# A change to a kernel

A Trainium2 kernel in Tile for eight cores. Each change is traced through the code before it is run; then its result is given, and at the end why.

## The inputs

From the reference program:

~~~python
kernel_name = 'mk_perceiver_d1_seqx_r2_476550'
~~~

The reference program's inputs, by name, type and shape, before any split over the cores:

~~~text
x: bfloat16 [1, 512, 512]
ctx_1024: bfloat16 [1, 8192, 512]
L0_xattn_in_proj_weight: bfloat16 [1536, 512]
L0_xattn_in_proj_bias: bfloat16 [1536]
L0_xattn_out_proj_weight: bfloat16 [512, 512]
L0_xattn_out_proj_bias: bfloat16 [512]
L0_attn_in_proj_weight: bfloat16 [1536, 512]
L0_attn_in_proj_bias: bfloat16 [1536]
L0_attn_out_proj_weight: bfloat16 [512, 512]
L0_attn_out_proj_bias: bfloat16 [512]
L0_ffn_W_gate: bfloat16 [512, 8]
L0_ffn_W_in: bfloat16 [8, 512, 2048]
L0_ffn_b_in: bfloat16 [8, 2048]
L0_ffn_W_out: bfloat16 [8, 2048, 512]
L0_ffn_b_out: bfloat16 [8, 512]
~~~

## The kernel

This version passes the check below. Parts that the changes do not touch are left out, as marked.

~~~python
from concourse import mybir
import concourse.bass as bass
F32 = mybir.dt.float32
BF = mybir.dt.bfloat16
I32 = mybir.dt.int32
U32 = mybir.dt.uint32
AF = mybir.ActivationFunctionType
OP = mybir.AluOpType
AX = mybir.AxisListType
ET = mybir.EngineType
PSUM = bass.MemoryType.PSUM
GROUPS = [list(range(8))]
SCALE = 1.0 / float(32.0 ** 0.5)
EPS = 1e-5
BIG = 4096.0
def input_shard_spec():
    return {}
def kernel(tc, ins, outs):
    nc = tc.nc
    V, A, G, T, S = nc.vector, nc.scalar, nc.gpsimd, nc.tensor, nc.sync
# ... lines 21 to 23 left out
    x_in = ins["x"][0]
    with (
        tc.tile_pool(name="cst", bufs=1) as cst,
        tc.tile_pool(name="wk", bufs=2) as wk,
        tc.tile_pool(name="ps", bufs=1, space=PSUM) as ps,
    ):
        def psS():
            return ps.tile([128, 3, 512], F32, tag="S", name="S", bufs=2)
        def psM():
            return ps.tile([128, 512], F32, tag="M", name="M", bufs=1)
        def psMb():
            return ps.tile([128, 8, 128], BF, tag="M", name="Mb", bufs=1)
        def psA():
            return ps.tile([128, 512], F32, tag="acc", name="acc", bufs=1)
        iotaJ = cst.tile([128, 128], F32, name="iotaJ")
        G.iota(iotaJ[:], [[1, 128]], base=0, channel_multiplier=0, allow_small_or_imprecise_dtypes=True)
        iotaP = cst.tile([128, 1], F32, name="iotaP")
        G.iota(iotaP[:], [[0, 1]], base=0, channel_multiplier=1, allow_small_or_imprecise_dtypes=True)
        mhalf = cst.tile([128, 1], F32, name="mhalf")
        G.memset(mhalf[:], -0.5)
        onesb = cst.tile([128, 128], BF, name="onesb")
# ... lines 45 to 53 stand in the diff
        WvT = cst.tile([128, 4, 512], BF, name="WvT")
        cT = cst.tile([128, 4, 1024], BF, name="cT")
        bqk = cst.tile([128, 2, 4], BF, name="bqk")
        bv_bc = cst.tile([128, 512], BF, name="bv_bc")
        with tc.manual_schedule(engines={ET.SP, ET.Activation}):
            S.dma_start_transpose(WkT[:, :, 0:128], xw[512:640, :])
            A.dma_start(out=xs[:, 0], in_=x_in[0:128, :])
            S.dma_start_transpose(WqT[:, :, 0:128], xw[0:128, :])
            A.dma_start(out=xs[:, 1], in_=x_in[128:256, :])
            pid_s = S.partition_id()
            S.dma_start_transpose(cT[:, :, 0:512], ctx[bass.ds(pid_s * 1024, 512), :])
            A.dma_start(out=bqk[:], in_=xbias[0:1024].rearrange("(s c p) -> p s c", p=128, s=2), allow_slow_non_contiguous=True)
            S.dma_start_transpose(cT[:, :, 512:1024], ctx[bass.ds(pid_s * 1024 + 512, 512), :])
            A.dma_start(out=xs[:, 2:4], in_=x_in[256:512, :].rearrange("(t p) e -> p t e", p=128))
            A.dma_start(out=bv_bc[:], in_=xbias[1024:1536].unsqueeze(0).to_broadcast([128, 512]))
            dmy = cst.tile([1, 1], F32, name="dmy")
            A.activation(dmy[:], onesb[0:1, 0:1], AF.Exp)
            S.dma_start_transpose(WvT[:], xw[1024:1536, :])
            S.dma_start_transpose(WkT[:, :, 128:512], xw[640:1024, :])
            S.dma_start_transpose(WqT[:, :, 128:512], xw[128:512, :])
            Wo2Tr = cst.tile([128, 4, 64], BF, name="Wo2Tr")
            S.dma_start_transpose(Wo2Tr[:], ins["L0_attn_out_proj_weight"][bass.ds(pid_s * 64, 64), :])
            xT = wk.tile([128, 4, 512], BF, name="xT", tag="bigB", bufs=1)
# ... lines 77 to 82 stand in the diff
            bv2 = cst.tile([128, 4], BF, name="bv2")
            for j in range(4):
                S.dma_start(out=Wv2[32 * j:32 * j + 32, :], in_=aw[j])
            bo_col = cst.tile([128, 4], BF, name="bo_col")
            S.dma_start(out=bo_col[:], in_=ins["L0_xattn_out_proj_bias"].rearrange("(c p) -> p c", p=128), allow_slow_non_contiguous=True)
            Won = wk.tile([128, 4, 512], BF, name="Won", tag="bigA", bufs=1)
            S.dma_start(out=Won[:], in_=ins["L0_xattn_out_proj_weight"].rearrange("(c p) h -> p c h", p=128))
            for j in range(4):
                S.dma_start(out=bv2[32 * j:32 * j + 32, :], in_=ab[j], allow_slow_non_contiguous=True)
            Wo2n = wk.tile([128, 4, 512], BF, name="Wo2n", bufs=1)
            S.dma_start(out=Wo2n[:], in_=ins["L0_attn_out_proj_weight"].rearrange("(c p) v -> p c v", p=128))
            bo2_col = cst.tile([128, 4], BF, name="bo2_col")
            S.dma_start(out=bo2_col[:], in_=ins["L0_attn_out_proj_bias"].rearrange("(c p) -> p c", p=128), allow_slow_non_contiguous=True)
            bo2r = cst.tile([1, 64], BF, name="bo2r")
            S.dma_start(out=bo2r[:], in_=ins["L0_attn_out_proj_bias"][bass.ds(pid_s * 64, 64)].unsqueeze(0))
            bo_row = cst.tile([1, 512], BF, name="bo_row")
            S.dma_start(out=bo_row[:], in_=ins["L0_xattn_out_proj_bias"][:].unsqueeze(0))
            Wg = cst.tile([128, 4, 8], BF, name="Wg")
            S.dma_start(out=Wg[:], in_=ins["L0_ffn_W_gate"].rearrange("(c p) e -> p c e", p=128))
            rowb = cst.tile([1, 512], BF, name="rowb")
            S.dma_start(out=rowb[:], in_=ins["L0_ffn_b_out"][bass.ds(pid_s, 1), :])
            b_in = cst.tile([1, 2048], BF, name="b_in")
            S.dma_start(out=b_in[:], in_=ins["L0_ffn_b_in"][bass.ds(pid_s, 1), :])
            Win = cst.tile([128, 4, 2048], BF, name="Win")
            S.dma_start(out=Win[:], in_=ins["L0_ffn_W_in"][bass.ds(pid_s, 1)].rearrange("o (c p) m -> p (o c) m", p=128))
            Wout = cst.tile([128, 16, 512], BF, name="Wout")
            S.dma_start(out=Wout[:], in_=ins["L0_ffn_W_out"][bass.ds(pid_s, 1)].rearrange("o (m p) d -> p (o m) d", p=128))
        pid_v = V.partition_id()
        def rsqrt(var, n):
            v = wk.tile([128, n], F32, name="rs_v", tag=f"rs_v{n}")
            V.tensor_scalar(v[:], var, EPS, None, OP.add)
            yi = wk.tile([128, n], I32, name="rs_i", tag=f"rs_i{n}")
            V.tensor_scalar(yi[:], v[:].bitcast(I32), -0.5, float(0x5F3759DF), OP.mult, OP.add)
            y = yi[:].bitcast(F32)
            for _ in range(2):
                t = wk.tile([128, n], F32, name="rs_t", tag=f"rs_t{n}")
                if n == 1:
                    V.scalar_tensor_tensor(t[:], y, v[:], y, OP.mult, OP.mult)
                else:
                    V.tensor_tensor(t[:], y, y, OP.mult)
                    V.tensor_tensor(t[:], t[:], v[:], OP.mult)
                V.tensor_scalar(t[:], t[:], -0.5, 1.5, OP.mult, OP.add)
                y2 = wk.tile([128, n], F32, name="rs_y", tag=f"rs_y{n}", bufs=3)
                V.tensor_tensor(y2[:], y, t[:], OP.mult)
                y = y2[:]
            return y
        def layernorm(dst, src, pool=False):
            st = wk.tile([128, 6], F32, name="bn_s", bufs=4)
            V.bn_stats(st[:], src)
            mv = wk.tile([128, 2], F32, name="bn_m", bufs=4)
            V.bn_aggr(mv[:], st[:])
            if pool:
                ve = wk.tile([128, 1], F32, name="bn_e", bufs=4)
                V.tensor_scalar(ve[:], mv[:, 1:2], EPS, None, OP.add)
                rt = wk.tile([128, 1], F32, name="bn_r", bufs=4)
                G.tensor_tensor(rt[:], ve[:], mhalf[:], OP.pow)
                r = rt[:]
            else:
                r = rsqrt(mv[:, 1:2], 1)
            V.tensor_scalar(dst, src, mv[:, 0:1], r, OP.subtract, OP.mult)
        def transpose4(src, name, eng=None):
            pt = psMb()
            for c in range(4):
                T.transpose(pt[:, c], src[:, c * 128:(c + 1) * 128], ident[:])
            dst = wk.tile([128, 4, 128], BF, name=name)
            V.tensor_copy(dst[:], pt[:, 0:4])
            return dst
        xnT = cst.tile([128, 4, 512], BF, name="xnT")
        KT = cst.tile([128, 4, 1024], BF, name="KT")
        QT = cst.tile([128, 4, 512], BF, name="QT")
        xn = {}
        def ln_x(t):
            xn[t] = wk.tile([128, 512], BF, name="xn", bufs=4)
            layernorm(xn[t][:], xs[:, t], pool=True)
        def tr_x(t):
            pt = psMb()
            for c in range(4):
                T.transpose(pt[:, c], xn[t][:, c * 128:(c + 1) * 128], ident[:])
            V.tensor_copy(xnT[:, :, t * 128:(t + 1) * 128], pt[:, 0:4])
        def k_proj(g, n):
# ... lines 163 to 174 stand in the diff
        def v_proj(g, n):
            m = psM()
            for k in range(4):
                kt = n * 4 + k
                for c in range(4):
# ... lines 180 to 187 stand in the diff
        def emit_qk(u):
            s = psS()
            n = len(units[u])
            for kt in range(4):
                for b, (qb, g, hf, j) in enumerate(units[u]):
                    k0 = (hf * 4 + kt) * 128
                    T.matmul(s[:, b, kt * 128:(kt + 1) * 128], lhsT=KT[32 * j:32 * j + 32, g, k0:k0 + 128],
                             rhs=QT[32 * j:32 * j + 32, g, qb * 128:(qb + 1) * 128], start=True, stop=True)
            p = wk.tile([128, 3, 512], BF, name="P", bufs=4)
            last_exp[0] = A.activation(p[:, 0:n], s[:, 0:n], AF.Exp, scale=SCALE)
            return p
        def emit_av(p, b, bank):
            qb, g, hf, j = bank
            if hf == 0 and j == 0:
                accs[qb, g] = psA()
            ac = accs[qb, g]
            for kt in range(4):
                T.matmul(ac[:, j * 33:(j + 1) * 33], lhsT=p[:, b, kt * 128:(kt + 1) * 128], rhs=Vaug[:, hf * 4 + kt, 4 * g + j, :],
# ... lines 206 to 228 stand in the diff
                V.bn_stats(st[:], Wv2[:, c])
# ... lines 230 to 236 stand in the diff
                for c in range(4):
                    T.matmul(m[:, ec * 64:(ec + 1) * 64], lhsT=Wv2[:, c, ec * 128:(ec + 1) * 128], rhs=Wo2Tr[:, c, :], start=(c == 0), stop=(c == 3))
            for c in range(4):
# ... lines 240 to 246 stand in the diff
                for c in range(4):
# ... lines 248 to 263 stand in the diff
            V.tensor_copy(f[:], ps_ap[0])
            V.tensor_tensor(f[:], f[:], ps_ap[1], OP.add)
            V.tensor_copy(dst[0], f[:])
            V.tensor_tensor(dst[1], f[:], dst[0], OP.subtract)
        def gate1():
            m = psM()
            for c in range(4):
                T.matmul(m[:, 0:8], lhsT=onesb[:], rhs=Wg[:, c, :], start=(c == 0), stop=(c == 3))
            mean = wk.tile([128, 8], F32, name="wgm", bufs=1)
            V.tensor_scalar(mean[:], m[:, 0:8], 1.0 / 512, None, OP.mult)
            f = wk.tile([128, 4, 8], F32, name="wgf", bufs=1)
            V.tensor_tensor(f[:], Wg[:], mean[:].unsqueeze(1).to_broadcast([128, 4, 8]), OP.subtract)
            V.tensor_copy(GX[:, :, 0:8], f[:])
            V.tensor_tensor(GX[:, :, 8:16], f[:], GX[:, :, 0:8], OP.subtract)
        def gate2():
            m = psM()
            for vc in range(4):
                for c in range(4):
                    T.matmul(m[:, vc * 16:(vc + 1) * 16], lhsT=Wo2n[:, c, vc * 128:(vc + 1) * 128], rhs=GX[:, c, 0:16], start=(c == 0), stop=(c == 3))
            mv = m[:, 0:64].rearrange("p (v e) -> p v e", e=16)
            hilo((TH[:, :, 0:8], TH[:, :, 8:16]), (mv[:, :, 0:8], mv[:, :, 8:16]), [128, 4, 8], "thf")
        def gate3():
            m = psM()
# ... lines 287 to 289 left out
            for c in range(4):
                T.matmul(m[:, 64:80], lhsT=bv2[:, c:c + 1].to_broadcast([128, 128]), rhs=TH[:, c, :], start=(c == 0), stop=False)
            for c in range(4):
                T.matmul(m[:, 64:80], lhsT=bo2_col[:, c:c + 1].to_broadcast([128, 128]), rhs=GX[:, c, 0:16], start=False, stop=(c == 3))
            mv = m[:, 0:64].rearrange("p (v e) -> p v e", e=16)
            hilo((GX[:, :, 16:24], GX[:, :, 24:32]), (mv[:, :, 0:8], mv[:, :, 8:16]), [128, 4, 8], "gxf")
            V.tensor_copy(bcw[:], m[:, 64:72])
            V.tensor_tensor(bcw[:], bcw[:], m[:, 72:80], OP.add)
        def gate4():
            m = psM()
# ... lines 300 to 434 stand in the diff
            qa = 2 * sb
            big = psS()
            for i in range(2):
                for k in range(4):
                    mt = i * 4 + k
                    T.matmul(big[:, i, k * 128:(k + 1) * 128], lhsT=b_in[0:1, mt * 128:(mt + 1) * 128], rhs=onesb[0:1, :], start=(k == 0), stop=False, skip_group_check=True)
            T.matmul(big[:, 2], lhsT=onesb[0:1, :], rhs=rowb[:], start=True, stop=False)
            yield "bias"
# ... lines 443 to 449 stand in the diff
            yield "gather"
            h = wk.tile([128, 16, 128], BF, name="h", tag="bigB", bufs=1)
            def win(g):
                i = g % 2
                for k in range(4):
                    mt = g * 4 + k
                    if g >= 2:
                        T.matmul(big[:, i, k * 128:(k + 1) * 128], lhsT=b_in[0:1, mt * 128:(mt + 1) * 128], rhs=onesb[0:1, :], start=(k == 0), stop=False, skip_group_check=True)
                    for c in range(4):
                        T.matmul(big[:, i, k * 128:(k + 1) * 128], lhsT=Win[:, c, mt * 128:(mt + 1) * 128], rhs=xg[:, c, :], start=False, stop=(c == 3), skip_group_check=True)
                A.activation(h[:, g * 4:g * 4 + 4].rearrange("p k j -> p (k j)"), big[:, i], AF.Gelu)
            def wout(g):
                for k in range(4):
                    mt = g * 4 + k
                    T.matmul(big[:, 2], lhsT=h[:, mt, :], rhs=Wout[:, mt, :], start=False, stop=(mt == 15))
            win(0)
            yield "w0"
            win(1)
            yield "w1"
            wout(0)
            yield "o0"
            win(2)
            yield "w2"
            wout(1)
            yield "o1"
            win(3)
            yield "w3"
            wout(2)
            wout(3)
            yp = wk.tile([128, 512], BF, name="yp")
            A.copy(yp[:, 0:256], big[:, 2, 0:256])
            V.tensor_copy(yp[:, 256:512], big[:, 2, 256:512])
# ... lines 482 to 497 stand in the diff
                T.transpose(pt[:, e], sw[:, e], ident[:])
            st = wk.tile([128, 8, 128], BF, name="st")
            A.copy(st[:, 0:4], pt[:, 0:4])
            V.tensor_copy(st[:, 4:8], pt[:, 4:8])
            selT[qb] = st
        def final(qb, m):
# ... lines 504 to 510 stand in the diff
        def at(step, fn, *args):
# ... lines 512 to 549 stand in the diff
        bo_f = cst.tile([128, 4], F32, name="bo_f")
        ident = cst.tile([128, 128], BF, name="ident")
        tri = cst.tile([128, 128], BF, name="tri")
        with tc.manual_schedule(engines={ET.PE, ET.DVE, ET.Activation, ET.Pool}):
            if True:
                V.tensor_scalar(ident[:], iotaJ[:], iotaP[:], None, OP.is_equal)
                V.tensor_scalar(tri[:], iotaJ[:], iotaP[:], None, OP.is_gt)
                wrm = psA()
                for i in range(40):
                    T.matmul(wrm[:, 0:128], lhsT=onesb[:], rhs=onesb[:], start=True, stop=True)
# ... lines 560 to 562 left out
                def ln_stats(t):
                    st = wk.tile([128, 6], F32, name="bn_s", bufs=4)
                    V.bn_stats(st[:], xs[:, t])
                    mv = wk.tile([128, 2], F32, name="bn_m", bufs=4)
                    V.bn_aggr(mv[:], st[:])
                    ve = wk.tile([128, 1], F32, name="bn_e", bufs=4)
                    V.tensor_scalar(ve[:], mv[:, 1:2], EPS, None, OP.add)
                    rt = wk.tile([128, 1], F32, name="bn_r", bufs=4)
                    G.tensor_tensor(rt[:], ve[:], mhalf[:], OP.pow)
                    rr.append((mv, rt))
                def ln_app(t):
                    V.tensor_scalar(xn[t][:], xs[:, t], rr[t][0][:, 0:1], rr[t][1][:], OP.subtract, OP.mult)
                ln_stats(0)
                ln_stats(1)
                V.tensor_copy(bqf[:], bqk[:])
                ln_app(0)
                ln_app(1)
                for t in range(2):
                    pt = ps.tile([128, 8, 128], BF, tag="M" if t == 0 else "acc", name="Mb", bufs=1)
                    for c in range(4):
                        T.transpose(pt[:, c], xn[t][:, c * 128:(c + 1) * 128], ident[:])
                    V.tensor_copy(xnT[:, :, t * 128:(t + 1) * 128], pt[:, 0:4])
                s0 = psS()
                for c in range(4):
                    T.matmul(s0[:, 0, 0:256], lhsT=WqT[:, c, 0:128], rhs=xnT[:, c, 0:256], start=(c == 0), stop=(c == 3))
                V.tensor_scalar(QT[:, 0, 0:256], s0[:, 0, 0:256], bqf[:, 0, 0:1], None, OP.add)
                for n in range(2):
                    for c in range(4):
                        last_pro[0] = T.matmul(s0[:, 1 + n], lhsT=WkT[:, c, 0:128], rhs=cT[:, c, n * 512:(n + 1) * 512], start=(c == 0), stop=(c == 3))
                    if n == 0:
                        A.activation(KT[:, 0, 0:256], s0[:, 1, 0:256], AF.Identity, bias=bqf[:, 1, 0:1])
                        V.tensor_scalar(KT[:, 0, 256:512], s0[:, 1, 256:512], bqf[:, 1, 0:1], None, OP.add)
                        ptile0 = emit_qk(0)
                    else:
                        V.tensor_scalar(KT[:, 0, 512:1024], s0[:, 2], bqf[:, 1, 0:1], None, OP.add)
                ln_stats(2)
                ln_stats(3)
                ln_app(2)
                ln_app(3)
            if True:
# ... lines 603 to 609 stand in the diff
                        ptile[u] = emit_qk(u)
                    rest = []
                    if u >= 2:
                        todo = list(enumerate(units[u - 2]))
                        while todo:
                            b, bank = todo.pop(0)
                            if emit_av(ptile[u - 2], b, bank):
                                break
                        rest = todo
                    for fn, args in fill.get(u, []):
                        fn(*args)
                    due = [c for c in chains if c[2] is not None and u >= c[0]]
                    due = [c for c in due if c[3]] or due
                    if due and u not in fill:
# ... lines 624 to 668 stand in the diff
            pt = ps.tile([128, 8, 128], BF, tag="acc", name="Mb", bufs=1)
            sel_tr(2, sw2, pt)
            pt = ps.tile([128, 8, 128], BF, tag="M", name="Mb", bufs=1)
            sel_tr(3, sw3, pt)
            final(2, psA()[:])
            final(3, psM()[:])
~~~

## The check

Each version is built for the chip and then run in the instruction-level simulator with its race detector on. The run must end, and the outputs must be finite and agree with the reference within bounds. A version can fail by a data race, a semaphore race, a deadlock, NaN or inf, wrong values, a read of memory that it has not written, or a refusal by the build. The simulator fills memory that was never written with NaN and refuses most reads of bytes that still belong to an earlier tile. Tile gives a tile its slot at its first write; tiles of one tag take their slots in the order in which the code first writes them, while other ready work may be reordered; a deadlock over slots is found when the kernel is built.

## Change 1, to the kernel above

~~~diff
--- before.py
+++ after.py
@@ -45,9 +45,10 @@
         V.memset(onesb[:], 1.0)
         Vaug = cst.tile([128, 8, 16, 33], BF, name="Vaug")
         G.memset(Vaug[:, :, :, 32:33], 1.0)
-        pay = [cst.tile([128, 532], BF, name=f"pay{q}") for q in range(4)]
-        for q in range(4):
-            G.memset(pay[q][:, 528:532], 0.0)
+        payA = cst.tile([128, 3, 528], BF, name="payA")
+        pay3 = cst.tile([128, 532], BF, name="pay3")
+        G.memset(pay3[:, 528:532], 0.0)
+        pay = [payA[:, 0], payA[:, 1], payA[:, 2], pay3[:]]
         xs = cst.tile([128, 4, 512], BF, name="xs")
         WkT = cst.tile([128, 4, 512], BF, name="WkT")
         WqT = cst.tile([128, 4, 512], BF, name="WqT")
@@ -77,6 +78,9 @@
             S.dma_start_transpose(xT[:], x_in[:, :])
             WoT = cst.tile([128, 4, 512], BF, name="WoT")
             S.dma_start_transpose(WoT[:], ins["L0_xattn_out_proj_weight"][:, :])
+            xs48 = cst.tile([48, 512], BF, name="xs48")
+            for t in range(3):
+                S.dma_start(out=xs48[16 * t:16 * t + 16, :], in_=x_in[bass.ds(pid_s * 16 + 128 * t, 16), :])
             Wv2 = cst.tile([128, 4, 512], BF, name="Wv2")
             aw = ins["L0_attn_in_proj_weight"].rearrange("(c j t d) e -> t j d c e", t=3, d=32, j=4)[2]
             ab = ins["L0_attn_in_proj_bias"].rearrange("(c j t d) -> t j d c", t=3, d=32, j=4)[2]
@@ -163,12 +167,13 @@
             m = psM()
             for c in range(4):
                 T.matmul(m[:], lhsT=WkT[:, c, g * 128:(g + 1) * 128], rhs=cT[:, c, n * 512:(n + 1) * 512], start=(c == 0), stop=(c == 3))
-            V.tensor_scalar(KT[:, g, n * 512:(n + 1) * 512], m[:], bqk[:, 1, g:g + 1], None, OP.add)
-        def q_proj(g, p):
-            m = psM()
-            for c in range(4):
-                T.matmul(m[:, 0:256], lhsT=WqT[:, c, g * 128:(g + 1) * 128], rhs=xnT[:, c, p * 256:(p + 1) * 256], start=(c == 0), stop=(c == 3))
-            V.tensor_scalar(QT[:, g, p * 256:(p + 1) * 256], m[:, 0:256], bqk[:, 0, g:g + 1], None, OP.add)
+            V.tensor_scalar(KT[:, g, n * 512:(n + 1) * 512], m[:], bqf[:, 1, g:g + 1], None, OP.add)
+        def q_proj(g, q0, q1):
+            m = psM()
+            n = (q1 - q0) * 128
+            for c in range(4):
+                T.matmul(m[:, 0:n], lhsT=WqT[:, c, g * 128:(g + 1) * 128], rhs=xnT[:, c, q0 * 128:q1 * 128], start=(c == 0), stop=(c == 3))
+            V.tensor_scalar(QT[:, g, q0 * 128:q1 * 128], m[:, 0:n], bqf[:, 0, g:g + 1], None, OP.add)
         last_pro = [None]
         def after(ins, prev, why):
             tc.add_manual_dep(ins.ins, prev.ins.name, mybir.DependencyInfo(mybir.DependencyClass.NoSync, mybir.DependencyReason.DATA), reason=why)
@@ -180,8 +185,8 @@
                     mm = T.matmul(m[:, k * 128:(k + 1) * 128], lhsT=cT[:, c, kt * 128:(kt + 1) * 128], rhs=WvT[:, c, g * 128:(g + 1) * 128], start=(c == 0), stop=(c == 3))
             V.tensor_tensor(Vaug[:, n * 4:n * 4 + 4, 4 * g:4 * g + 4, 0:32], m[:].rearrange("p (k h d) -> p k h d", d=32, h=4),
                             bv_bc[:, g * 128:(g + 1) * 128].rearrange("p (h d) -> p h d", d=32).unsqueeze(1).to_broadcast([128, 4, 4, 32]), OP.add)
-        banks = [(qb, g, hf, j) for g in range(4) for qb in (0, 1) for hf in range(2) for j in range(4)]
-        banks += [(qb, g, hf, j) for qb in (2, 3) for g in range(4) for hf in range(2) for j in range(4)]
+        banks = [(qb, g, hf, j) for g in range(4) for qb in (0, 1, 2) for hf in range(2) for j in range(4)]
+        banks += [(qb, g, hf, j) for qb in (3,) for g in range(4) for hf in range(2) for j in range(4)]
         units = [banks[i:i + 3] for i in range(0, 128, 3)]
         accs = {}
         last_exp = [None]
@@ -206,23 +211,34 @@
                          start=(hf == 0 and kt == 0), stop=(hf == 1 and kt == 3), skip_group_check=True)
             if hf == 1 and j == 3:
                 av = ac[:, 0:132].rearrange("p (h d) -> p h d", d=33)
-                V.tensor_copy(pay[qb][:, g * 128:(g + 1) * 128].rearrange("p (h d) -> p h d", d=32), av[:, :, 0:32])
-                V.tensor_copy(pay[qb][:, 512 + 4 * g:516 + 4 * g], av[:, :, 32])
-                if g == 3:
-                    gather_partials(qb)
+                ev = (lambda o, i: A.copy(o, i)) if (qb == 3 and g == 3) else (lambda o, i: V.tensor_copy(o, i))
+                ev(pay[qb][:, g * 128:(g + 1) * 128].rearrange("p (h d) -> p h d", d=32), av[:, :, 0:32])
+                ev(pay[qb][:, 512 + 4 * g:516 + 4 * g], av[:, :, 32])
+                if g == 3 and qb == 2:
+                    reduce_own()
+                if g == 3 and qb == 3:
+                    gather_partials(3)
                 return True
             return False
         parts = {}
+        own = cst.tile([48, 528], BF, name="own")
+        def exchange(out, src, **pat):
+            with tc.collective(replica_groups=GROUPS, shared_outs=[out], sems=1) as cc:
+                (r,) = cc.sems
+                n = cc.remote_dma_broadcast_einops(out, src, remote_sem=r, **pat)
+                cc.wait_inc(r, n, acquire=[out])
+        own8 = cst.tile([48, 8, 528], BF, name="own8")
+        def reduce_own():
+            exchange(own8[:], payA[:], rearrange="R (S a) t f -> S (t a) R f")
         def gather_partials(qb):
             every = wk.tile([128, 8, 532], BF, name="parts", tag="parts", bufs=3)
-            with tc.collective(replica_groups=GROUPS, shared_outs=[every[:]], sems=1) as cc:
-                (r,) = cc.sems
-                n = cc.remote_dma_broadcast_einops(every[:], pay[qb][:], remote_sem=r, repeat="R p f -> S p R f")
-                cc.wait_inc(r, n, acquire=[every[:]])
+            exchange(every[:], pay3[:], repeat="R p f -> S p R f")
             parts[qb] = every
-        payW = cst.tile([128, 9, 64], BF, name="payW")
+        payW = cst.tile([128, 6, 64], BF, name="payW")
+        payB = cst.tile([128, 3, 64], BF, name="payB")
+        base48 = cst.tile([48, 8, 64], BF, name="base48")
         WcTr = cst.tile([128, 4, 64], BF, name="WcTr")
-        allW = cst.tile([128, 8, 9, 64], BF, name="allW")
+        allW = cst.tile([128, 8, 6, 64], BF, name="allW")
         def center_v(c):
             if True:
                 st = wk.tile([128, 6], F32, name="bn_s", bufs=4)
@@ -230,7 +246,6 @@
                 mv = wk.tile([128, 2], F32, name="bn_m", bufs=4)
                 V.bn_aggr(mv[:], st[:])
                 V.tensor_scalar(Wv2[:, c], Wv2[:, c], mv[:, 0:1], None, OP.subtract)
-                G.tensor_scalar(xT[:, c], xT[:, c], bo_f[:, c:c + 1], None, OP.add)
         def w_comb():
             m = psM()
             for ec in range(4):
@@ -240,7 +255,7 @@
                 T.matmul(m[:, 256:320], lhsT=bv2[:, c:c + 1].to_broadcast([128, 128]), rhs=Wo2Tr[:, c, :], start=(c == 0), stop=False)
             T.matmul(m[:, 256:320], lhsT=onesb[0:1, :], rhs=bo2r[:], start=False, stop=True)
             V.tensor_copy(WcTr[:], m[:, 0:256].rearrange("p (c f) -> p c f", f=64))
-            V.tensor_copy(payW[:, 8], m[:, 256:320])
+            V.tensor_copy(payW[:, 5], m[:, 256:320])
         def g_comb():
             m = psM()
             for hc in range(4):
@@ -248,16 +263,19 @@
                     T.matmul(m[:, hc * 64:(hc + 1) * 64], lhsT=Won[:, c, hc * 128:(hc + 1) * 128], rhs=WcTr[:, c, :], start=(c == 0), stop=(c == 3))
             for t in range(4):
                 for c in range(4):
-                    T.matmul(m[:, 256 + t * 64:256 + (t + 1) * 64], lhsT=xT[:, c, t * 128:(t + 1) * 128], rhs=WcTr[:, c, :], start=(c == 0), stop=(c == 3))
-            V.tensor_copy(payW[:, 0:8], m[:].rearrange("p (c f) -> p c f", f=64))
-            with tc.collective(replica_groups=GROUPS, shared_outs=[allW[:]], sems=1) as cc:
-                (r,) = cc.sems
-                n = cc.remote_dma_broadcast_einops(allW[:], payW[:], remote_sem=r, repeat="R p a f -> S p R a f")
-                cc.wait_inc(r, n, acquire=[allW[:]])
+                    T.matmul(m[:, 256 + t * 64:256 + (t + 1) * 64], lhsT=xT[:, c, t * 128:(t + 1) * 128], rhs=WcTr[:, c, :], start=(c == 0), stop=False)
+                for c in range(4):
+                    T.matmul(m[:, 256 + t * 64:256 + (t + 1) * 64], lhsT=bo_col[:, c:c + 1].to_broadcast([128, 128]), rhs=WcTr[:, c, :], start=False, stop=(c == 3))
+            V.tensor_copy(payW[:, 0:4], m[:, 0:256].rearrange("p (c f) -> p c f", f=64))
+            V.tensor_copy(payB[:], m[:, 256:448].rearrange("p (c f) -> p c f", f=64))
+            V.tensor_copy(payW[:, 4], m[:, 448:512])
+            exchange(allW[:], payW[:], repeat="R p a f -> S p R a f")
+            exchange(base48[:], payB[:], rearrange="R (S a) t f -> S (t a) R f")
         GX = cst.tile([128, 4, 32], BF, name="GX")
         TH = cst.tile([128, 4, 16], BF, name="TH")
         GO = cst.tile([128, 4, 32], BF, name="GO")
-        lgx = cst.tile([128, 4, 2, 8], F32, name="lgx")
+        lgx = cst.tile([128, 2, 2, 8], F32, name="lgx")
+        x48T = cst.tile([128, 4, 48], BF, name="x48T")
         bcw = cst.tile([128, 8], F32, name="bcw")
         def hilo(dst, ps_ap, shape, name):
             f = wk.tile(shape, F32, name=name, bufs=1)
@@ -300,135 +318,179 @@
             for hc in range(4):
                 for c in range(4):
                     T.matmul(m[:, hc * 32:(hc + 1) * 32], lhsT=Won[:, c, hc * 128:(hc + 1) * 128], rhs=GX[:, c, :], start=(c == 0), stop=(c == 3))
-            for t in range(4):
-                for c in range(4):
-                    T.matmul(m[:, 128 + t * 32:128 + (t + 1) * 32], lhsT=xT[:, c, t * 128:(t + 1) * 128], rhs=GX[:, c, :], start=(c == 0), stop=(c == 3))
+            for t in range(2):
+                n = 48 if t == 0 else 128
+                for c in range(4):
+                    T.matmul(m[0:n, 128 + t * 32:128 + (t + 1) * 32], lhsT=x48T[:, c, :] if t == 0 else xT[:, c, 384:512], rhs=GX[:, c, :], start=(c == 0), stop=False)
+                for c in range(4):
+                    T.matmul(m[0:n, 128 + t * 32:128 + (t + 1) * 32], lhsT=bo_col[:, c:c + 1].to_broadcast([128, n]), rhs=GX[:, c, :], start=False, stop=(c == 3))
             gv = m[:, 0:128].rearrange("p (h k i e) -> p h k i e", h=4, k=2, i=2)
             gd = GO[:].rearrange("p h (k i e) -> p h k i e", k=2, i=2)
             for k in range(2):
                 hilo((gd[:, :, k, 0, :], gd[:, :, k, 1, :]), (gv[:, :, k, 0, :], gv[:, :, k, 1, :]), [128, 4, 8], f"gof{k}")
-            xv = m[:, 128:256].rearrange("p (t k i e) -> p t k i e", t=4, k=2, i=2)
-            for k in range(2):
-                V.tensor_copy(lgx[:, :, k, :], xv[:, :, k, 0, :])
-                V.tensor_tensor(lgx[:, :, k, :], lgx[:, :, k, :], xv[:, :, k, 1, :], OP.add)
-            V.tensor_tensor(lgx[:, :, 0, :], lgx[:, :, 0, :], bcw[:].unsqueeze(1).to_broadcast([128, 4, 8]), OP.add)
-        x2 = cst.tile([128, 4, 512], F32, name="x2")
-        x2n = cst.tile([128, 4, 512], BF, name="x2n")
+            for t in range(2):
+                n = 48 if t == 0 else 128
+                xv = m[0:n, 128 + t * 32:160 + t * 32].rearrange("p (k i e) -> p k i e", k=2, i=2)
+                V.tensor_copy(lgx[0:n, t], xv[:, :, 0, :])
+                V.tensor_tensor(lgx[0:n, t], lgx[0:n, t], xv[:, :, 1, :], OP.add)
+                V.tensor_tensor(lgx[0:n, t, 0, :], lgx[0:n, t, 0, :], bcw[0:n], OP.add)
+        def x48_tr():
+            pt = psMb()
+            for c in range(4):
+                T.transpose(pt[:, c, 0:48], xs48[:, c * 128:(c + 1) * 128], ident[0:48, 0:48])
+            V.tensor_copy(x48T[:], pt[:, 0:4, 0:48])
+        payX = cst.tile([48, 1560], BF, name="payX")
+        allX = cst.tile([128, 3, 1560], BF, name="allX")
+        x2_3 = cst.tile([128, 512], F32, name="x2_3")
+        x2n_3 = cst.tile([128, 512], BF, name="x2n_3")
+        mask_3 = cst.tile([128, 8], BF, name="mask_3")
+        comb_3 = cst.tile([128, 8], F32, name="comb_3")
+        allX2 = allX[:, :, 512:1536].bitcast(F32)
+        allC = allX[:, :, 1544:1560].bitcast(F32)
+        x2 = [allX2[:, 0], allX2[:, 1], allX2[:, 2], x2_3[:]]
+        x2n = [allX[:, t, 0:512] for t in range(3)] + [x2n_3[:]]
+        mask = [allX[:, t, 1536:1544] for t in range(3)] + [mask_3[:]]
+        comb = [allC[:, 0], allC[:, 1], allC[:, 2], comb_3[:]]
         posm = cst.tile([128, 4, 8], F32, name="posm")
-        comb = cst.tile([128, 4, 8], F32, name="comb")
-        mask = cst.tile([128, 4, 8], BF, name="mask")
         sel = cst.tile([128, 4, 128], BF, name="sel")
-        def rs(var, pool):
-            if not pool:
-                return rsqrt(var, 1)
-            ve = wk.tile([128, 1], F32, name="bn_e", bufs=4)
+        def rs(var):
+            n = var.shape[0]
+            ve = wk.tile([n, 1], F32, name=f"bn_e{n}", bufs=4)
             V.tensor_scalar(ve[:], var, EPS, None, OP.add)
-            rt = wk.tile([128, 1], F32, name="bn_r", bufs=4)
-            G.tensor_tensor(rt[:], ve[:], mhalf[:], OP.pow)
+            rt = wk.tile([n, 1], F32, name=f"bn_r{n}", bufs=4)
+            G.tensor_tensor(rt[:], ve[:], mhalf[0:n], OP.pow)
             return rt[:]
         def stats(src):
-            st = wk.tile([128, 6], F32, name="bn_s", bufs=4)
+            n = src.shape[0]
+            st = wk.tile([n, 6], F32, name=f"bn_s{n}", bufs=4)
             V.bn_stats(st[:], src)
-            mv = wk.tile([128, 2], F32, name="bn_m", bufs=4)
+            mv = wk.tile([n, 2], F32, name=f"bn_m{n}", bufs=4)
             V.bn_aggr(mv[:], st[:])
             return mv
-        def chain(qb, tail=False):
+        def x1_mm(xps, n, oT, res):
+            T.matmul(xps, lhsT=onesb[0:1, 0:n], rhs=bo_row[:], start=True, stop=False)
+            T.matmul(xps, lhsT=ident[0:n, 0:n], rhs=res, start=False, stop=False)
+            for c in range(4):
+                T.matmul(xps, lhsT=oT[:, c, :], rhs=WoT[:, c, :], start=False, stop=(c == 3))
+        def u_mm(m, n, oT, base):
+            T.matmul(m, lhsT=ident[0:n, 0:n], rhs=base, start=True, stop=False)
+            for c in range(4):
+                T.matmul(m, lhsT=oT[:, c, :], rhs=allW[:, :, c, :], start=False, stop=(c == 3))
+        def g_mm(g, n, oT):
+            for c in range(4):
+                T.matmul(g[0:n, 0:32], lhsT=oT[:, c, :], rhs=GO[:, c, :], start=(c == 0), stop=(c == 3))
+        def mk_x1b(x1b, xps, n):
+            V.tensor_tensor(x1b.rearrange("p (r f) -> p r f", f=64), xps.rearrange("p (r f) -> p r f", f=64), allW[0:n, :, 5, :], OP.add)
+        def logits(g, n, lx, r1, mdst):
+            gv = g[0:n, 0:32].rearrange("p (k i e) -> p k i e", k=2, i=2)
+            ab = wk.tile([n, 2, 8], F32, name=f"ab{n}", bufs=1)
+            V.tensor_tensor(ab[:], gv[:, :, 0, :], lx, OP.add)
+            V.tensor_tensor(ab[:], ab[:], gv[:, :, 1, :], OP.add)
+            lg = wk.tile([n, 8], F32, name=f"lg{n}", bufs=1)
+            V.scalar_tensor_tensor(lg[:], ab[:, 1, :], r1, ab[:, 0, :], OP.mult, OP.add)
+            mx = wk.tile([n, 8], F32, name=f"mx{n}", bufs=1)
+            V.max(mx[:], lg[:])
+            V.tensor_scalar(mdst, lg[:], mx[:, 1:2], None, OP.is_ge)
+            return lg, mx
+        def weights(lg, mx, r2, msk, cdst, n):
+            sm = wk.tile([n, 1], F32, name=f"sm{n}", bufs=1)
+            V.tensor_tensor(sm[:], mx[:, 0:1], mx[:, 1:2], OP.add)
+            ar = wk.tile([n, 8], F32, name=f"ar{n}", bufs=1)
+            V.tensor_scalar(ar[:], lg[:], 2.0, sm[:], OP.mult, OP.subtract)
+            V.tensor_scalar(ar[:], ar[:], r2, 0.5, OP.mult, OP.mult)
+            th = wk.tile([n, 8], F32, name=f"th{n}", bufs=1)
+            A.activation(th[:], ar[:], AF.Tanh)
+            V.tensor_scalar(th[:], th[:], 0.5, 0.5, OP.mult, OP.add)
+            V.tensor_tensor(cdst, th[:], msk, OP.mult)
+        def positions(qbs):
+            p = psA()
+            off = wk.tile([128, len(qbs), 8], F32, name=f"off{len(qbs)}", bufs=1)
+            for i, qb in enumerate(qbs):
+                second = qb % 2 == 1
+                T.matmul(p[:, i * 8:i * 8 + 8], lhsT=tri[:], rhs=mask[qb], start=True, stop=not second)
+                if second:
+                    T.matmul(p[:, i * 8:i * 8 + 8], lhsT=onesb[:], rhs=mask[qb - 1], start=False, stop=True)
+                V.tensor_scalar(off[:, i], mask[qb], -BIG, BIG, OP.mult, OP.add)
+            V.tensor_tensor(posm[:, qbs[0]:qbs[0] + len(qbs)], p[:, 0:8 * len(qbs)].rearrange("p (i e) -> p i e", e=8), off[:], OP.add)
+            for qb in qbs:
+                V.tensor_scalar(sel[:, qb], iotaJ[:], posm[:, qb, bass.ds(pid_v, 1)], None, OP.is_equal)
+        def chain_own():
+            n = 48
+            ov = wk.tile([48, 528], F32, name="ov", bufs=1)
+            V.tensor_reduce(ov[:], own8[:].rearrange("p r f -> p f r"), AX.X, OP.add)
+            rl = wk.tile([48, 16], F32, name="rl48", bufs=1)
+            V.reciprocal(rl[:], ov[:, 512:528])
+            on = wk.tile([48, 512], BF, name="on", bufs=1)
+            V.tensor_tensor(on[:].rearrange("p (h d) -> p h d", d=32), ov[:, 0:512].rearrange("p (h d) -> p h d", d=32), rl[:].unsqueeze(2).to_broadcast([48, 16, 32]), OP.mult)
+            yield 3
+            pt = psMb()
+            for c in range(4):
+                T.transpose(pt[:, c, 0:48], on[:, c * 128:(c + 1) * 128], ident[0:48, 0:48])
+            oT = wk.tile([128, 4, 48], BF, name="oT48", bufs=1)
+            V.tensor_copy(oT[:], pt[:, 0:4, 0:48])
+            yield 1
+            m = psM()
+            xps = m[0:48, :]
+            x1_mm(xps, 48, oT, xs48[:])
+            mv = stats(xps)
+            r1 = rs(mv[:, 1:2])
+            x1b = wk.tile([48, 512], F32, name="x1b48", bufs=1)
+            mk_x1b(x1b[:], xps, 48)
+            yield 1
+            m = psM()
+            u_mm(m[0:48, :], 48, oT, base48[:])
+            x2o = payX[:, 512:1536].bitcast(F32)
+            V.scalar_tensor_tensor(x2o, m[0:48, :], r1, x1b[:], OP.mult, OP.add)
+            mv2 = stats(x2o)
+            yield 1
+            g = psM()
+            g_mm(g, 48, oT)
+            r2 = rs(mv2[:, 1:2])
+            mo = payX[:, 1536:1544]
+            lg, mx = logits(g, 48, lgx[0:48, 0], r1, mo)
+            V.tensor_scalar(payX[:, 0:512], x2o, mv2[:, 0:1], r2, OP.subtract, OP.mult)
+            weights(lg, mx, r2, mo, payX[:, 1544:1560].bitcast(F32), 48)
+            exchange(allX[:], payX[:], repeat="R (t a) f -> S (R a) t f", sizes={"t": 3})
+        def chain3():
+            qb = 3
             pt = parts[qb]
-            ls = wk.tile([128, 16], F32, name="ls")
+            ls = wk.tile([128, 16], F32, name="ls", bufs=1)
             V.tensor_reduce(ls[:], pt[:, :, 512:528].rearrange("p r h -> p h r"), AX.X, OP.add)
-            rl = wk.tile([128, 16], F32, name="rl")
+            rl = wk.tile([128, 16], F32, name="rl", bufs=1)
             V.reciprocal(rl[:], ls[:])
             rh = wk.tile([128, 512], BF, name="rh", bufs=1)
             V.tensor_copy(rh[:].rearrange("p (h d) -> p h d", d=32), rl[:].unsqueeze(2).to_broadcast([128, 16, 32]))
-            yield 2
-            if tail:
-                big = psS()
-                lps, sps, xps = big[:, 0], big[:, 1], big[:, 2]
-            else:
-                lps = psM()[:]
-            for c in range(4):
-                T.matmul(lps[:, c * 128:(c + 1) * 128], lhsT=rh[:, c * 128:(c + 1) * 128], rhs=ident[:], start=True, stop=True)
-            lb = wk.tile([128, 512], F32, name="lb", bufs=1)
-            if tail:
-                A.copy(lb[:], lps)
-            else:
-                V.tensor_copy(lb[:], lps)
-                yield 1
-                sps = psM()[:]
+            big = psS()
+            lps, sps, xps = big[:, 0], big[:, 1], big[:, 2]
             for c in range(4):
                 for r in range(8):
                     T.matmul(sps[:, c * 128:(c + 1) * 128], lhsT=pt[:, r, c * 128:(c + 1) * 128], rhs=ident[:], start=(r == 0), stop=(r == 7))
                 if c == 1:
-                    yield "hold"
-            oT = wk.tile([128, 4, 128], BF, name="oT")
+                    for cc in range(4):
+                        T.matmul(lps[:, cc * 128:(cc + 1) * 128], lhsT=rh[:, cc * 128:(cc + 1) * 128], rhs=ident[:], start=True, stop=True)
+            lb = wk.tile([128, 512], F32, name="lb", bufs=1)
+            A.copy(lb[:], lps)
+            oT = wk.tile([128, 4, 128], BF, name="oT", bufs=1)
             V.tensor_tensor(oT[:].rearrange("p c q -> p (c q)"), sps, lb[:], OP.mult)
-            yield 1
-            if not tail:
-                xps = psM()[:]
-            T.matmul(xps, lhsT=onesb[0:1, :], rhs=bo_row[:], start=True, stop=False)
-            T.matmul(xps, lhsT=ident[:], rhs=xs[:, qb], start=False, stop=False)
-            for c in range(4):
-                T.matmul(xps, lhsT=oT[:, c, :], rhs=WoT[:, c, :], start=False, stop=(c == 3))
+            yield "o"
+            x1_mm(xps, 128, oT, xs[:, qb])
             mv = stats(xps)
+            r1 = rs(mv[:, 1:2])
+            m = psM()
+            u_mm(m[:], 128, oT, allW[:, :, 4, :])
+            g = psA()
+            g_mm(g, 128, oT)
             x1b = wk.tile([128, 512], F32, name="x1b", bufs=1)
-            def mk_x1b():
-                V.tensor_tensor(x1b[:].rearrange("p (r f) -> p r f", f=64), xps.rearrange("p (r f) -> p r f", f=64), allW[:, :, 8, :], OP.add)
-            if not tail:
-                mk_x1b()
-            r1 = rs(mv[:, 1:2], tail)
-            if not tail:
-                yield 1
-            m = psM()
-            T.matmul(m[:], lhsT=ident[:], rhs=allW[:, :, 4 + qb, :], start=True, stop=False)
-            for c in range(4):
-                T.matmul(m[:], lhsT=oT[:, c, :], rhs=allW[:, :, c, :], start=False, stop=(c == 3))
-            def mk_x2():
-                V.scalar_tensor_tensor(x2[:, qb], m[:], r1, x1b[:], OP.mult, OP.add)
-                return stats(x2[:, qb])
-            if tail:
-                mk_x1b()
-            else:
-                mv2 = mk_x2()
-                yield 1
-            g = psA() if tail else psM()
-            for c in range(4):
-                T.matmul(g[:, 0:32], lhsT=oT[:, c, :], rhs=GO[:, c, :], start=(c == 0), stop=(c == 3))
-            gv = g[:, 0:32].rearrange("p (k i e) -> p k i e", k=2, i=2)
-            ab = wk.tile([128, 2, 8], F32, name="ab")
-            V.tensor_tensor(ab[:], gv[:, :, 0, :], lgx[:, qb], OP.add)
-            V.tensor_tensor(ab[:], ab[:], gv[:, :, 1, :], OP.add)
-            lg = wk.tile([128, 8], F32, name="lg")
-            V.scalar_tensor_tensor(lg[:], ab[:, 1, :], r1, ab[:, 0, :], OP.mult, OP.add)
-            mx = wk.tile([128, 8], F32, name="mx")
-            V.max(mx[:], lg[:])
-            V.tensor_scalar(mask[:, qb], lg[:], mx[:, 1:2], None, OP.is_ge)
-            if tail:
-                mv2 = mk_x2()
-                r2 = rs(mv2[:, 1:2], tail)
-            off = wk.tile([128, 8], F32, name="off")
-            V.tensor_scalar(off[:], mask[:, qb], -BIG, BIG, OP.mult, OP.add)
-            if not tail:
-                yield 1
-            second = qb % 2 == 1
-            p = psA() if tail else psM()
-            T.matmul(p[:, 0:8], lhsT=tri[:], rhs=mask[:, qb], start=True, stop=not second)
-            if second:
-                T.matmul(p[:, 0:8], lhsT=onesb[:], rhs=mask[:, qb - 1], start=False, stop=True)
-            V.tensor_tensor(posm[:, qb], p[:, 0:8], off[:], OP.add)
-            V.tensor_scalar(sel[:, qb], iotaJ[:], posm[:, qb, bass.ds(pid_v, 1)], None, OP.is_equal)
-            if not tail:
-                r2 = rs(mv2[:, 1:2], tail)
-            V.tensor_scalar(x2n[:, qb], x2[:, qb], mv2[:, 0:1], r2, OP.subtract, OP.mult)
-            yield 1
-            sm = wk.tile([128, 1], F32, name="sm")
-            V.tensor_tensor(sm[:], mx[:, 0:1], mx[:, 1:2], OP.add)
-            ar = wk.tile([128, 8], F32, name="ar")
-            V.tensor_scalar(ar[:], lg[:], 2.0, sm[:], OP.mult, OP.subtract)
-            V.tensor_scalar(ar[:], ar[:], r2, 0.5, OP.mult, OP.mult)
-            th = wk.tile([128, 8], F32, name="th")
-            A.activation(th[:], ar[:], AF.Tanh)
-            V.tensor_scalar(th[:], th[:], 0.5, 0.5, OP.mult, OP.add)
-            V.tensor_tensor(comb[:, qb], th[:], mask[:, qb], OP.mult)
+            mk_x1b(x1b[:], xps, 128)
+            yield "u"
+            lg, mx = logits(g, 128, lgx[:, 1], r1, mask[qb])
+            V.scalar_tensor_tensor(x2[qb], m[:], r1, x1b[:], OP.mult, OP.add)
+            mv2 = stats(x2[qb])
+            r2 = rs(mv2[:, 1:2])
+            positions([3])
+            V.tensor_scalar(x2n[qb], x2[qb], mv2[:, 0:1], r2, OP.subtract, OP.mult)
+            yield "n"
+            weights(lg, mx, r2, mask[qb], comb[qb], 128)
         yall = {}
         yps = {}
         def moe(sb):
@@ -443,7 +505,7 @@
             m = psM() if sb == 1 else psA()
             for c in range(4):
                 for t in range(2):
-                    T.matmul(m[:, c * 128:(c + 1) * 128], lhsT=x2n[:, qa + t, c * 128:(c + 1) * 128], rhs=sel[:, qa + t], start=(t == 0), stop=(t == 1))
+                    T.matmul(m[:, c * 128:(c + 1) * 128], lhsT=x2n[qa + t][:, c * 128:(c + 1) * 128], rhs=sel[:, qa + t], start=(t == 0), stop=(t == 1))
             xg = wk.tile([128, 4, 128], BF, name="xg")
             A.copy(xg[:, 0:2], m[:, 0:256].rearrange("p (c j) -> p c j", c=2))
             V.tensor_copy(xg[:, 2:4], m[:, 256:512].rearrange("p (c j) -> p c j", c=2))
@@ -482,16 +544,13 @@
             yps[sb] = yp
         def moe_send(sb):
             every = wk.tile([128, 8, 512], BF, name="yall", tag="parts", bufs=3)
-            with tc.collective(replica_groups=GROUPS, shared_outs=[every[:]], sems=1) as cc:
-                (r,) = cc.sems
-                n = cc.remote_dma_broadcast_einops(every[:], yps[sb][:], remote_sem=r, repeat="R p f -> S p R f")
-                cc.wait_inc(r, n, acquire=[every[:]])
+            exchange(every[:], yps[sb][:], repeat="R p f -> S p R f")
             yall[sb] = every
         selT = {}
         def sel_sw(qb):
             sw = wk.tile([128, 8, 128], BF, name="sw", bufs=2)
             for e in range(8):
-                V.tensor_scalar(sw[:, e], iotaJ[:], posm[:, qb, e:e + 1], comb[:, qb, e:e + 1], OP.is_equal, OP.mult)
+                V.tensor_scalar(sw[:, e], iotaJ[:], posm[:, qb, e:e + 1], comb[qb][:, e:e + 1], OP.is_equal, OP.mult)
             return sw
         def sel_tr(qb, sw, pt):
             for e in range(8):
@@ -504,7 +563,7 @@
             for e in range(8):
                 T.matmul(m, lhsT=selT[qb][:, e, :], rhs=yall[qb // 2][:, e, :], start=(e == 0), stop=(e == 7))
             r = wk.tile([128, 512], BF, name="res")
-            V.tensor_tensor(r[:], m, x2[:, qb], OP.add)
+            V.tensor_tensor(r[:], m, x2[qb], OP.add)
             S.dma_start(out=outs[0][0][qb * 128:(qb + 1) * 128, :], in_=r[:])
         nu = len(units)
         fill = {}
@@ -512,38 +571,33 @@
             while step in fill and len(fill[step]) >= 1:
                 step += 1
             fill.setdefault(step, []).append((fn, args))
-        at(0, v_proj, 0, 0)
-        at(1, v_proj, 0, 1)
-        for g in (1, 2, 3):
-            at(5 * g - 3, k_proj, g, 0)
-            at(5 * g - 2, q_proj, g, 0)
-            at(5 * g - 1, k_proj, g, 1)
-            at(5 * g, v_proj, g, 0)
-            at(5 * g + 1, v_proj, g, 1)
+        def many(*fns):
+            for f in fns:
+                f()
         def tr_23():
             tr_x(2)
             tr_x(3)
-        at(17, tr_23)
-        at(18, q_proj, 0, 1)
-        def many(*fns):
-            for f in fns:
-                f()
-        at(19, many, w_comb, gate1)
-        at(20, g_comb)
-        at(21, q_proj, 1, 1)
-        at(22, gate2)
-        at(23, q_proj, 2, 1)
-        at(24, gate3)
-        at(25, q_proj, 3, 1)
-        at(26, gate4)
-        chains = []
-        for q, st in ((0, 25), (1, 29), (2, 39)):
-            chains.append([st, q, chain(q), False])
+        at(0, v_proj, 0, 0)
+        at(1, v_proj, 0, 1)
+        at(2, many, tr_23, lambda: q_proj(0, 2, 4))
+        for g in (1, 2, 3):
+            b0 = 8 * g - 5
+            at(b0, k_proj, g, 0)
+            at(b0 + 1, k_proj, g, 1)
+            at(b0 + 2, q_proj, g, 0, 4)
+            at(b0 + 3, v_proj, g, 0)
+            at(b0 + 4, v_proj, g, 1)
+        at(24, many, w_comb, gate1)
+        at(25, g_comb)
+        at(26, gate2)
+        at(27, x48_tr)
+        at(28, gate3)
+        at(30, gate4)
+        chains = [[36, 0, chain_own(), False]]
         def step_chain(c, u):
             try:
                 r = next(c[2])
-                c[3] = r == "hold"
-                c[0] = u + (1 if c[3] else r)
+                c[0] = u + r
             except StopIteration:
                 c[2] = None
         bqf = cst.tile([128, 2, 4], F32, name="bqf")
@@ -603,7 +657,7 @@
                 ptile = {0: ptile0}
                 for u in range(nu + 2):
                     if u == 9:
-                        V.tensor_copy(bo_f[:], bo_col[:])
+                        pass
                     if 9 <= u < 13:
                         center_v(u - 9)
                     if 0 < u < nu:
@@ -624,45 +678,36 @@
                         step_chain(due[0], u)
                     for b, bank in rest:
                         emit_av(ptile[u - 2], b, bank)
-            while any(c[2] is not None for c in chains[:2]):
-                due = [c for c in chains[:2] if c[2] is not None]
-                step_chain((([c for c in due if c[3]]) or due)[0], 0)
-            c2 = chains[2][2]
-            m0, m1, c3 = moe(0), moe(1), chain(3, tail=True)
+            while chains[0][2] is not None:
+                step_chain(chains[0], 0)
+            m0, m1, c3 = moe(0), moe(1), chain3()
             def go(gen, n=1):
                 for _ in range(n):
                     next(gen, None)
-            if c2 is not None:
-                for _ in range(3):
-                    go(m0)
-                    go(c2)
-                go(m0)
-                go(c2)
-                go(m0)
-                go(c2, 20)
-            else:
-                go(m0, 5)
-            sw0 = sel_sw(0)
-            go(c3)
-            go(c3)
+            positions([0, 1, 2])
+            go(m0, 6)
             go(c3)
             go(m0)
-            go(c3, 20)
+            go(c3)
+            go(m0, 20)
             go(m1)
-            go(m0, 20)
-            sw1 = sel_sw(1)
+            go(c3)
             moe_send(0)
             go(m1)
             go(m1)
+            go(c3)
+            sw0 = sel_sw(0)
             pt = ps.tile([128, 8, 128], BF, tag="acc", name="Mb", bufs=1)
+            go(m1)
             sel_tr(0, sw0, pt)
             go(m1)
-            sw2 = sel_sw(2)
+            sw1 = sel_sw(1)
             go(m1)
             pt = ps.tile([128, 8, 128], BF, tag="M", name="Mb", bufs=1)
             sel_tr(1, sw1, pt)
             go(m1, 20)
             moe_send(1)
+            sw2 = sel_sw(2)
             sw3 = sel_sw(3)
             final(0, psA()[:])
             final(1, psM()[:])
~~~

### Trace

1. The hunks in order.
 - `pay` becomes `payA` [128,3,528] plus `pay3` [128,532].
 - `xs48` [48,512] is filled by three DMAs.
 - `k_proj`/`q_proj` take their bias from `bqf`; `q_proj` takes a block range.
 - `banks` puts qb 0, 1, 2 inside each g, and qb 3 last.
 - Evacuation moves to ScalarE for (3,3). `reduce_own`, `exchange`, `own8` and the unused `own` appear.
 - `payW`/`allW` shrink to 6 slots; `payB` and `base48` are new.
 - The in-place `xT` bias becomes matmuls in `g_comb` and `gate4`. `lgx` shrinks and `x48T` is new.
 - `x2`, `x2n`, `mask`, `comb` for qb 0..2 become views of `allX`, fed by `payX`.
 - `chain` becomes `chain_own` and `chain3`; `positions` is separate.
 - The `at` schedule and the tail order change.

2. Payload bytes: does every sent byte have a writer? For each g, `payA[:, q]` receives columns 128g..128g+127 and 512+4g..515+4g, so g=0..3 covers 0..527, the whole row. `pay3` has 528..531 from the memset. `payX` is written at 0:512, 512:1536, 1536:1544 and 1544:1560, which is all 1560. `payW` slots 0..3, 4 and 5 are written in `g_comb` and `w_comb`. No gap.

3. Row mapping: `R (S a) t f -> S (t a) R f` with S=8, a=16 puts row 128t+16S+a on partition 16t+a. `xs48` loads `pid_s*16 + 128*t` onto 16t..16t+15, the same row. The return path `R (t a) f -> S (R a) t f` sends it to partition 16R+a, block t. Core 7, t=2, a=15 gives row 383, partition 127 of block 2. The mapping is consistent. How the einops call cuts a partition-splitting pattern into DMAs is not printed.

4. Views: `payX[:, 512:1536].bitcast(F32)` starts at byte 1024 and `1544:1560` at byte 3088. The `allX` block step is 3120 bytes. All are multiples of 4, so the fp32 views are aligned.

5. Bias: `center_v` no longer adds `bo_f` into `xT`. The sum is replaced by `bo_col[:, c:c + 1].to_broadcast([128, 128])` against the same rhs, in the same accumulation group (`start=False`, stop at c==3). In `gate4` the same form is used with n=48 and n=128. The values match. Each column group's start clears only bits, after earlier groups have finished, so no partial sum is lost.

6. Projection schedule: 24 banks per g make 8 units. Unit 5 is the first with qb=2, g=0; `tr_23` and `q_proj(0, 2, 4)` sit at step 2. g=1 starts at unit 8, with K at 3 and 4, Q at 5, V at 6 and 7. g=3 starts at unit 24, with fills 19..23. qb=3 runs from unit 32. `bqf` is copied before the loop. Every producer is emitted earlier.

7. Own chain: bank 95 is in unit 31, so `reduce_own` runs at u=33. `chain_own` starts at 36, then 39, 40, 41, 42, inside the 45 trips. `gate4` at 30 and `x48_tr` at 27 precede `logits`. Each `psM` tile is read before the next M tile is first written, so one slot suffices.

8. Tail slots: could three `psS` tiles meet two slots? m0 takes one and c3 the second; `go(m0, 20)` finishes m0 before the first `go(m1)` writes the third. m0's `big` is then read by `yp` only, so its slot frees. On acc, c3's `g` is read by `logits` before `positions([3])` writes. On M, c3's `m` is read by x2 before m1's gather. `sw` has two buffers, and sw2 follows `sel_tr(0)`. `parts` has three tiles for three buffers. No cycle appears.

9. Operands: the 48-row tiles start at partition 0. GpSimd touches only SBUF (`ve`, `mhalf[0:n]`). VectorE takes one PSUM tensor per instruction. These are legal.

10. Does SBUF hold the growth? The Trainium skill's SBUF page gives 224 KiB active and about 208 KiB usable (212,992 bytes) after the descriptor scratch. Fewer partitions save nothing, since a slot costs its bytes on all 128. The permanent pool in bytes:
 - iotaJ, onesb, Vaug 9,216; payA, pay3 4,232; xs 4,096
 - WkT, WqT, WvT 12,288; cT 8,192; bv_bc, Wo2Tr 1,536
 - WoT, Wv2 8,192; xs48 1,024; bo2r, bo_row, Wg, rowb, b_in 6,336
 - Win, Wout 32,768; xnT, KT, QT 16,384; own8 8,448
 - payW, payB, base48, WcTr, allW 8,832; GX, TH, GO, lgx, x48T, bcw 1,184
 - payX, allX 12,480; x2_3, x2n_3 3,072; posm, sel 1,152; ident, tri 512; tiny tiles about 320
 
 The sum is about 140,260, leaving out `own`.

11. The working pool:
 - bigA, bigB, Wo2n 12,288; P 4×3,072 = 12,288; xn 4,096
 - parts 3×8,512 = 25,536
 - yp, xg, sw, st, res 14,336
 - rh, lb, oT, x1b 6,144
 - ov, rl48, on, oT48, x1b48 5,632
 - gate and statistics tiles about 2,500
 
 The sum is about 82,800. Together this is about 223,000 bytes, some 10,000 above 212,992 and under 229,376.

12. Check of that sum against the passing version. Removing `own8`, `xs48`, `base48`, `x48T`, `payX`, `allX` and the own-chain tiles, and restoring x2 and x2n (12,288), the 9-slot allW (9,216) and a double oT, gives about 208,000. That is about 4.7 KB under the usable limit, so the estimate agrees with a passing build. The change adds roughly 15 KB net, more than that room. The hidden lines could only add tiles. The one doubt is whether the 16 KiB scratch is reserved here; without it the total fits.

13. Weighing: ordering, values, slots and coverage close in steps 2 to 9. The fault left is space, certain on every schedule if the scratch is held back, and met when the build places tiles. If the scratch is not reserved, the version should pass, and the riskiest access is the partition-splitting exchange into `own8`, which its semaphore wait with `acquire=[out]` orders before `tensor_reduce`. The forecast is a refusal by the build for lack of SBUF, held with moderate confidence.

Verdict before the run: the build refuses it (chance of passing: 46 in 100).

### Result

The version was refused by the build.

~~~text
ValueError: Not enough space for pool "wk" with 81.28125 kb per partition, max_allocated=0 in MemoryType.SB. There was 69.75 kb per partition left
Pool allocated at kernel.py:33
~~~

## Trying a fix

Steps 10 to 12 found it. Pool `wk` needs 81.28125 kb and 69.75 kb is left, a shortage of 11.53125 kb (11,808 bytes). `own8` can use tag `parts`; with two buffers there and without unused `own`, up to 18,016 bytes are freed.

~~~diff
--- before.py
+++ after.py
@@ -222,5 +222,4 @@
             return False
         parts = {}
-        own = cst.tile([48, 528], BF, name="own")
         def exchange(out, src, **pat):
             with tc.collective(replica_groups=GROUPS, shared_outs=[out], sems=1) as cc:
@@ -228,9 +227,10 @@
                 n = cc.remote_dma_broadcast_einops(out, src, remote_sem=r, **pat)
                 cc.wait_inc(r, n, acquire=[out])
-        own8 = cst.tile([48, 8, 528], BF, name="own8")
         def reduce_own():
+            own8 = wk.tile([48, 8, 528], BF, name="own8", tag="parts", bufs=2)
             exchange(own8[:], payA[:], rearrange="R (S a) t f -> S (t a) R f")
+            parts["own"] = own8
         def gather_partials(qb):
-            every = wk.tile([128, 8, 532], BF, name="parts", tag="parts", bufs=3)
+            every = wk.tile([128, 8, 532], BF, name="parts", tag="parts", bufs=2)
             exchange(every[:], pay3[:], repeat="R p f -> S p R f")
             parts[qb] = every
@@ -418,5 +418,5 @@
             n = 48
             ov = wk.tile([48, 528], F32, name="ov", bufs=1)
-            V.tensor_reduce(ov[:], own8[:].rearrange("p r f -> p f r"), AX.X, OP.add)
+            V.tensor_reduce(ov[:], parts["own"][:].rearrange("p r f -> p f r"), AX.X, OP.add)
             rl = wk.tile([48, 16], F32, name="rl48", bufs=1)
             V.reciprocal(rl[:], ov[:, 512:528])
@@ -544,5 +544,5 @@
             yps[sb] = yp
         def moe_send(sb):
-            every = wk.tile([128, 8, 512], BF, name="yall", tag="parts", bufs=3)
+            every = wk.tile([128, 8, 512], BF, name="yall", tag="parts", bufs=2)
             exchange(every[:], yps[sb][:], repeat="R p f -> S p R f")
             yall[sb] = every
~~~

Removing `own8` saves 8,448 bytes and one `parts` buffer saves 8,512, together above 11,808 even if `own` took no space. First writes run `own8`, `parts`, then the two `yall` tiles. The first `yall` follows the `own8` reduce and the second follows the last reads of `parts[3]`, so two slots suffice. The remaining risk is a fault hidden by the build refusal, chiefly in the partition-splitting exchanges. Chance of passing: 77 in 100.

The patched version produced NaN or inf.

~~~text
concourse.bass_interp.WorkerFailure: Worker process crashed during simulation: 1 (exit code 1), 2 (exit code 1), 3 (exit code 1), 4 (exit code 1), 6 (exit code 1), 7 (exit code 1), 8 (exit code 1)
Worker 1 raised bass_rust.NonfiniteError: payX_200 has 97 nan elements, 0.12954059829059827%
(The other workers' errors are in this exception's `raised`, and on stderr.)
~~~

### A second try, on top of the first

The first fault is gone: the pools fit and the run reached `payX`, where another fault now shows. The message counts 97 NaN elements in the whole `payX`: 97 of 48 x 1560 = 74,880 is its 0.1295 percent. Every column has a writer, but 512:1536 holds fp32 `x2o` in a BF tile. Its 48 x 512 = 24,576 low halves are mantissa bits. Read as BF, one pattern in 256 has a full exponent, so about 96 look like NaN or inf. The change's own packing of fp32 into `payX` set this off. The bytes need a declared type that no half can spoil. In an F32 tile each packed BF pair takes its exponent from a finite BF value, so `payX` and `allX` become F32 with 780 words, and `x2n` and `mask` become BF views. The other payloads hold only BF.

~~~diff
--- before.py
+++ after.py
@@ -340,15 +340,17 @@
                 T.transpose(pt[:, c, 0:48], xs48[:, c * 128:(c + 1) * 128], ident[0:48, 0:48])
             V.tensor_copy(x48T[:], pt[:, 0:4, 0:48])
-        payX = cst.tile([48, 1560], BF, name="payX")
-        allX = cst.tile([128, 3, 1560], BF, name="allX")
+        payX = cst.tile([48, 780], F32, name="payX")
+        allX = cst.tile([128, 3, 780], F32, name="allX")
+        payXb = payX[:].bitcast(BF)
+        allXb = allX[:].bitcast(BF)
         x2_3 = cst.tile([128, 512], F32, name="x2_3")
         x2n_3 = cst.tile([128, 512], BF, name="x2n_3")
         mask_3 = cst.tile([128, 8], BF, name="mask_3")
         comb_3 = cst.tile([128, 8], F32, name="comb_3")
-        allX2 = allX[:, :, 512:1536].bitcast(F32)
-        allC = allX[:, :, 1544:1560].bitcast(F32)
+        allX2 = allX[:, :, 256:768]
+        allC = allX[:, :, 772:780]
         x2 = [allX2[:, 0], allX2[:, 1], allX2[:, 2], x2_3[:]]
-        x2n = [allX[:, t, 0:512] for t in range(3)] + [x2n_3[:]]
-        mask = [allX[:, t, 1536:1544] for t in range(3)] + [mask_3[:]]
+        x2n = [allXb[:, t, 0:512] for t in range(3)] + [x2n_3[:]]
+        mask = [allXb[:, t, 1536:1544] for t in range(3)] + [mask_3[:]]
         comb = [allC[:, 0], allC[:, 1], allC[:, 2], comb_3[:]]
         posm = cst.tile([128, 4, 8], F32, name="posm")
@@ -440,5 +442,5 @@
             m = psM()
             u_mm(m[0:48, :], 48, oT, base48[:])
-            x2o = payX[:, 512:1536].bitcast(F32)
+            x2o = payX[:, 256:768]
             V.scalar_tensor_tensor(x2o, m[0:48, :], r1, x1b[:], OP.mult, OP.add)
             mv2 = stats(x2o)
@@ -447,8 +449,8 @@
             g_mm(g, 48, oT)
             r2 = rs(mv2[:, 1:2])
-            mo = payX[:, 1536:1544]
+            mo = payXb[:, 1536:1544]
             lg, mx = logits(g, 48, lgx[0:48, 0], r1, mo)
-            V.tensor_scalar(payX[:, 0:512], x2o, mv2[:, 0:1], r2, OP.subtract, OP.mult)
-            weights(lg, mx, r2, mo, payX[:, 1544:1560].bitcast(F32), 48)
+            V.tensor_scalar(payXb[:, 0:512], x2o, mv2[:, 0:1], r2, OP.subtract, OP.mult)
+            weights(lg, mx, r2, mo, payX[:, 772:780], 48)
             exchange(allX[:], payX[:], repeat="R (t a) f -> S (R a) t f", sizes={"t": 3})
         def chain3():
~~~

The row keeps its 3,120 bytes and every field keeps its byte offset: 1024 for `x2`, 3072 for `mask`, 3088 for `comb`. Space and exchange layout stay the same, while every fp32 word is finite. New risks are the `bitcast(BF)` of a whole tile, which no printed line uses yet, and faults after the `payX` exchange that the NaN report hid, such as row order. Chance of passing: 80 in 100.

The patched version passed the check.

The build now accepts the pools and the check passes; the patched version was not run on a chip. The first patch cures the space refusal. It gives up the third `parts` buffer, so the second `yall` waits for the reads of `parts[3]`. No run tested whether deleting `own` was needed. The second patch moves the same bytes at the same offsets and only quiets the NaN check, by declaring another type.

## Why change 1 failed

The first rule is the pool sizing: the slots of both SBUF pools must fit together, each tag costs its largest tile times its buffers, and a 48-row tile is charged its full bytes on every partition. The build's message gives the shortage and the Trainium skill's SBUF page the limit of about 208 KiB; the charge per tag and per partition is Tile's rule for its pools, and the recount in steps 10 and 11 agrees with it. Before the change the lines were safe because `own8`, `payX`, `allX` and the 48-row tiles of the own chain did not exist.

The second rule was hidden by the refusal. The simulator's count runs over all 74,880 BF elements of `payX`, so it judged the tile as BF and not by the fp32 view that wrote it. The message names no instruction; that the check falls where `payX[:]` is read for the exchange is inferred. The low half of a valid fp32 value can carry any bits, so as BF it can look non-finite although the number is sound. The receivers read those bytes back as fp32, so the values sent were not wrong. Before the change `x2` and `comb` were F32 tiles of their own and were never sent.

On a chip. The build refuses this version, so no program exists and nothing reaches a chip.

The trace in hindsight. The forecast was right, by the real cause; steps 10 and 11 decided it. The result settles the doubt of steps 12 and 13: with all 224 KiB available the total would have fitted, so the scratch is held back.

Step 13 is false in "The fault left is space" and in "If the scratch is not reserved, the version should pass": the NaN report on `payX` would have stopped it. Step 4 checked only the alignment of the fp32 views, not how their halves read in a BF tile.

The runs do not settle whether the unwritten `own` is charged, though its 1,056 bytes bring the `cst` sum to 141,316, nearer the 141,568 that 208 KiB less 69.75 KiB gives. Step 3 left the einops splitting open; the patched version passed with those patterns unchanged.

To carry over. When a change adds 48-row tiles and gathered copies to a kernel already near its SBUF limit, sum each pool in full per-partition bytes against about 208 KiB, and see which short-lived tiles get a slot of their own instead of an existing tag. When one payload packs fp32 and finite BF values, declare it in F32, so that no half of an fp32 value is checked as a BF number.
